# A change to a kernel

A Trainium2 kernel in raw Bass. Each change is traced through the code before it is run; then its result is given, and at the end why.

## The inputs

From the reference program:

~~~python
kernel_name = 'mk_adaln_d1_jaxref_r2_e56152'
_drawn_inputs = setup_inputs
def setup_inputs(seed: int=0):
    np.random.seed(seed)
    _w = jnp.asarray
    def _L0_attn_setup():
        import jax, jax.numpy as jnp
        import numpy as np
        EPS = 1e-12
        key = jax.random.key(seed)
        k1, k2 = jax.random.split(key)
        b, n, d = (4, 2048, 512)
        x = jax.random.normal(k1, (b, n, d), dtype=jnp.float32)
        W_qkva = jax.random.normal(k2, (3 * d, d), dtype=jnp.float32) * 0.02
        gamma = jnp.ones((d,), dtype=jnp.float32)
        return {'x': x, 'W_qkva': W_qkva, 'gamma': gamma}
    _L0_attn_in = _L0_attn_setup()
    def _L0_ffn_setup():
        import jax, jax.numpy as jnp
        import numpy as np
        BLOCK = 16
        _GRID = jnp.array([0.0, 0.5, 1.0, 1.5, 2.0, 3.0, 4.0, 6.0], dtype=jnp.float32)
        _MID = jnp.array([0.25, 0.75, 1.25, 1.75, 2.5, 3.5, 5.0], dtype=jnp.float32)
        def fp4_quant_dequant(x):
            shape = x.shape
            xb = x.reshape(shape[:-1] + (shape[-1] // BLOCK, BLOCK))
            scale = jnp.max(jnp.abs(xb), axis=-1, keepdims=True) / 6.0
            scale = jnp.maximum(scale, jnp.float32(1e-12))
            xn = xb / scale
            idx = jnp.searchsorted(_MID, jnp.abs(xn))
            q = _GRID[idx] * jnp.sign(xn) * scale
            return q.reshape(shape)
        def fp4_linear(x, w):
            xq = fp4_quant_dequant(x)
            wq = fp4_quant_dequant(w)
            return jnp.einsum('bsk,nk->bsn', xq, wq)
        key = jax.random.key(seed)
        k1, k2, k3, k4 = jax.random.split(key, 4)
        H, I = (512, 1408)
        x = jax.random.normal(k1, (4, 2048, H), dtype=jnp.float32)
        w_gate = jax.random.normal(k2, (I, H), dtype=jnp.float32) * 0.02
        w_up = jax.random.normal(k3, (I, H), dtype=jnp.float32) * 0.02
        w_down = jax.random.normal(k4, (H, I), dtype=jnp.float32) * 0.02
        return {'x': x, 'w_gate': w_gate, 'w_up': w_up, 'w_down': w_down}
    _L0_ffn_in = _L0_ffn_setup()
    _L0_c = _w((lambda *s: np.random.randn(*s).astype(np.float32) * 0.05)(2, 512))
    _L0_wmod = _w((lambda *s: np.random.randn(*s).astype(np.float32) * 0.05)(512, 6 * 512) * 512 ** (-0.5))
    _d = {'L0_attn_x': _L0_attn_in['x'], 'L0_attn_W_qkva': _L0_attn_in['W_qkva'], 'L0_attn_gamma': _L0_attn_in['gamma'], 'L0_ffn_w_gate': _L0_ffn_in['w_gate'], 'L0_ffn_w_up': _L0_ffn_in['w_up'], 'L0_ffn_w_down': _L0_ffn_in['w_down'], 'L0_c': _L0_c, 'L0_wmod': _L0_wmod}
    _x0 = _d['L0_attn_x']
    _d['L0_attn_x'] = jax.random.normal(jax.random.fold_in(jax.random.key(seed), 1), (2, 4096, 512), dtype=_x0.dtype)
    del _x0
    return _d
def setup_inputs(seed=0):
    import zlib
    import numpy as np
    out = dict(_drawn_inputs(seed))
    spreads = {'L0_attn_gamma': (1.0, 0.6)}
    factors = {'L0_ffn_w_gate': 2.689}
    for name, (base, spread) in spreads.items():
        noise = np.random.default_rng([zlib.crc32(name.encode()), seed]).standard_normal(out[name].shape)
        drawn = base * np.exp(spread * noise) if base else spread * noise
        out[name] = jnp.asarray(drawn.astype(out[name].dtype))
    for name, factor in factors.items():
        out[name] = (out[name] * factor).astype(out[name].dtype)
    return out
~~~

## The kernel

This version passes the check below. Parts that the changes do not touch are left out, as marked.

~~~python
from contextlib import ExitStack
import concourse.bass as bass
from concourse import mybir
ALU = mybir.AluOpType
ACT = mybir.ActivationFunctionType
AX = mybir.AxisListType
F32 = mybir.dt.float32
F16 = mybir.dt.float16
BF16 = mybir.dt.bfloat16
I32 = mybir.dt.int32
P = 128
LN_EPS = 1e-5
NORM_EPS = 1e-12
SCALE_EPS = 1e-12
BLOCK = 16
# ... lines 16 to 19 left out
MAGIC = 1.5 * 2.0 ** 22
UNDER_ONE = 1.0 - 2.0 ** -22
TO_STEP = 2.0 ** 22
def adaln_block_kernel(nc, x, w_qkva, gamma, w_gate, w_up, w_down, c, w_mod, out):
    B, S, D = x.shape
    F = w_gate.shape[0]
    KD = D // P
    KF = F // P
    GT = 512
    NJ = GT // P
# ... lines 30 to 33 left out
    CHUNKS = [(s, min(GT, F - s)) for s in range(0, F, GT)]
    NC = len(CHUNKS)
    NBX, NBF = D // BLOCK, F // BLOCK
# ... lines 37 to 43 left out
    out_tile = out.rearrange("b (t p) d -> (b t) p d", p=P)
    with ExitStack() as ctx:
        def sb(name, shape, dt=F32):
            return ctx.enter_context(nc.sbuf_tensor(name, shape, dt))
        def sem(name):
            return ctx.enter_context(nc.semaphore(name))
# ... lines 50 to 53 left out
        wd_hi, wd_lo = (t[:, :].rearrange("p (k n) -> p k n", k=KF) for t in wd_flat)
# ... lines 55 to 65 left out
        def col(name, n=1):
            if name not in cols:
                cols[name] = (sum(k for _, k in cols.values()), n)
            at, n = cols[name]
# ... lines 70 to 77 left out
        bank = [ctx.enter_context(nc.psum_tensor(f"bank{n}", [P, 512], F32)) for n in range(8)]
        LEAD = 3
        def wait(eng, s, value):
            if not (isinstance(value, int) and value <= 0):
                eng.wait_ge(s, value)
# ... lines 83 to 117 left out
        decay = [view(GT) for _ in range(2)]
# ... lines 119 to 122 left out
        uT[0] = view(KD * GT).bitcast(F16).rearrange("p (h j k t) -> p h j k t", h=2, j=NJ, k=KD)
        state = [view(GT) for _ in range(CH)]
# ... lines 125 to 166 left out
        ROWS = ((1, one_ca, 1.0), (0, sa, 0.0), (4, one_cb, 1.0), (3, sbb, 0.0), (5, gb, 0.0))
# ... lines 168 to 172 left out
        def spread_row(eng, n, loaded):
            eng.dma_start(ROWS[n][1][:, :, :], mod_dram[n].unsqueeze(0).broadcast_to([P, B, D])).then_inc(loaded, 16)
        assert KF == (B - 1) * NG + LEAD and CH == NG - LEAD - 1
# ... lines 176 to 178 left out
        def w_turns(i, kind):
            if kind == "gate, up":
                return [(w_half[:, half, w * D:(w + 1) * D], dst[:, :, bass.ds(i * P + w * F, P)])
                        for half, dst in enumerate((wgu_hi, wgu_lo)) for w in range(2)]
            return [(w_half[:, half, k0 * P:k1 * P], dst[:, k0:k1, bass.ds((i - KF) * P, P)])
                    for half, dst in enumerate((wd_hi, wd_lo)) for k0, k1 in ((0, KF // 2), (KF // 2, KF))]
        def w_width(kind):
            return 2 * D if kind == "gate, up" else F
# ... lines 187 to 195 left out
        s_h = [view(NBF) for _ in range(2)]
        r_h, sn_h = view(NBF), [view(NBF) for _ in range(2)]
        assert used[0] <= ARENA - 3 * NJ * D
        used[0] = ARENA - 3 * NJ * D
        gated = [view(D) for _ in range(2)]
        used[0] = ARENA - 2 * NJ * D
        h = [view(F) for _ in range(2)]
        x_res = [view(D) for _ in range(2)]
        used[0] = 0
        h_half = [view(F).bitcast(F16).rearrange("p (h d) -> p h d", h=2) for _ in range(2)]
        hT = [view(F).bitcast(F16).rearrange("p (h k t) -> p h k t", h=2, k=KF) for _ in range(2)]
        used[0] = 4 * NJ * D
        t_h, step_h = view(F), view(F).bitcast(BF16)[:, 0:F]
        BN, MEAN, VAR, RSTD, MR, SMAX, TWO_P, PH, DSC, HK = (slice(0, 6), slice(6, 7), slice(7, 8), slice(8, 9),
# ... lines 210 to 221 stand in the diff
        xq_amax_ready, xq_scale_ready, xq_recip_ready = sem("xq_amax_ready"), sem("xq_scale_ready"), sem("xq_recip_ready")
        xq_y_ready, xq_step_ready = sem("xq_y_ready"), sem("xq_step_ready")
        xq_sum_ready, xq_grid_ready, xq_minus_scale_ready = sem("xq_sum_ready"), sem("xq_grid_ready"), sem("xq_minus_scale_ready")
        xq_ready, x_hi_ready, x_lo_ready = sem("xq_ready"), sem("x_hi_ready"), sem("x_lo_ready")
        gate_ready, up_ready, silu_gate_ready = sem("gate_ready"), sem("up_ready"), sem("silu_gate_ready")
        hidden_ready, hq_amax_ready, hq_scale_ready = sem("hidden_ready"), sem("hq_amax_ready"), sem("hq_scale_ready")
        hq_recip_ready, hq_largest_ready, hq_two_over_p_ready = sem("hq_recip_ready"), sem("hq_largest_ready"), sem("hq_two_over_p_ready")
        hq_p_ready, hq_y_ready, hq_step_ready = sem("hq_p_ready"), sem("hq_y_ready"), sem("hq_step_ready")
        hq_sum_ready, hq_grid_ready = sem("hq_sum_ready"), sem("hq_grid_ready")
        hq_factor_ready, hq_minus_scale_ready, hq_ready = sem("hq_factor_ready"), sem("hq_minus_scale_ready"), sem("hq_ready")
        down_scale_ready, h_hi_ready, h_lo_ready = sem("down_scale_ready"), sem("h_hi_ready"), sem("h_lo_ready")
        down_ready, gated_ready, x2_ready = sem("down_ready"), sem("gated_ready"), sem("x2_ready")
        with nc.Block() as block:
            @block.sync
            def _(sp):
# ... lines 237 to 255 left out
                def turn_u(i, p):
                    sp.wait_ge(u_lo_ready, NJ * (i + 1))
                    wait(sp, q_ready, CH * (i - 1))
                    sp.nop(nofuse=True)
# ... lines 260 to 272 left out
                for half, raw in enumerate(raw_down):
                    load_maximum(raw, w_down[half * D // 2:(half + 1) * D // 2], 2)
# ... lines 275 to 281 left out
                def group(i, p, b, first, last, kind):
                    if b == B - 1 and last:
# ... lines 284 to 288 left out
                    if kind:
                        wait(sp, w_lo_ready, i)
# ... lines 291 to 293 left out
                        else:
                            sp.dma_start(w_raw[:, 0:D], w_down_tile[i - KF][:, 0:D]).then_inc(w_loaded, 16)
                            sp.dma_start(w_raw[:, D:F], w_down_tile[i - KF][:, D:F]).then_inc(w_loaded, 16)
                    if not (isinstance(i, int) and i + 2 >= NGA):
                        sp.wait_ge(ssq_ready, NJ * (i + 1))
                        sp.dma_start(xs[p], x_group[i + 2]).then_inc(xs_loaded[p], 16)
                    if not (b == 0 and first):
# ... lines 301 to 304 left out
                    if not (b == B - 1 and last):
                        turn_u(i + 1, 1 - p)
                    if kind:
                        sp.wait_ge(w_lo_ready, i + 1)
                        sp.nop(nofuse=True)
                        for src, dst in w_turns(i, kind):
                            sp.dma_start(dst, src, transpose=True).then_inc(wT_loaded, 16)
                def turn_x(i, p):
                    sp.wait_ge(x_lo_ready, i + 1)
                    sp.nop(nofuse=True)
                    wait(sp, up_ready, NC * (i - 1))
                    sp.nop(nofuse=True)
                    sp.dma_start(xT[p].rearrange("p h k t -> p (h k) t"), x_half[p].rearrange("p h d -> p (h d)"),
                                 transpose=True).then_inc(xT_loaded[p], 16)
                def turn_h(i, p):
                    sp.wait_ge(h_lo_ready, i + 1)
                    sp.nop(nofuse=True)
                    wait(sp, down_ready, i - 1)
# ... lines 323 to 328 stand in the diff
                def store(i, p):
                    sp.wait_ge(x2_ready, i + 1)
                    sp.dma_start(out_tile[i], gated[p]).then_inc(out_stored[p], 16)
                def slot(i, p):
                    static = isinstance(i, int)
                    if not (static and i < 0):
                        turn_h(i, p)
                    if not (static and i + 3 >= NTA):
                        turn_x(i + 3, 1 - p)
                    if not (static and i + 6 >= NTA):
                        load_normalised(i + 6, p)
                    if not (static and i < 1):
                        store(i - 1, 1 - p)
                    if not (static and i + 1 >= NTA):
                        load_residual(i + 1, 1 - p)
# ... lines 344 to 347 left out
                sp.wait_ge(x1_ready, NJ * NGA)
                sp.dma_start(x1_group[NGA - 1], xr).then_inc(x1_stored, 16)
                sp.wait_ge(x1_stored, 16 * NGA)
                for t in range(-1, 3):
                    slot(t, t % 2)
# ... lines 353 to 361 stand in the diff
            def _(pool):
                pool.memset(ident[:, :], 0.0).then_inc(ident_zero, 1)
                for t, value in ((minus_half, -0.5), (minus_one, -1.0), (ln_eps, LN_EPS),
                                 (h_minus, -(2.0 ** (H_BITS - 1))), (spare, 1.0)):
                    pool.memset(t[:, :], value).then_inc(ident_zero, 1)
# ... lines 367 to 372 left out
                def adaln(i, p, b, after_shift=None):
                    pool.wait_ge(mv_ready, NJ * (i + 1))
                    pool.tensor_tensor(rstd[:, p, :], mv[:, p, :, 1], ln_eps[:, 0:NJ], ALU.add).then_inc(var_ready, 1)
# ... lines 376 to 383 left out
                    for j in range(NJ):
# ... lines 385 to 387 left out
                        pool.tensor_tensor(u[:, j, :], u[:, j, :], sa[:, b, :], ALU.add).then_inc(h_ready, 1)
# ... lines 389 to 398 left out
                def w_scales(i, kind):
                    pool.wait_ge(w_r_ready, i + 1)
                    if kind == "gate, up":
                        s = w_s[:, 0:2 * NBX].rearrange("p (w n) -> p w n", w=2)
                        k = col("w_minus_k", 3)[:, 0:2].unsqueeze(2).broadcast_to([P, 2, NBX])
                    else:
                        s, k = w_s, col("w_minus_k", 3)[:, 2:3].broadcast_to([P, NBF])
                    pool.tensor_tensor(s, s, k, ALU.mult).then_inc(w_sn_ready, 1)
                def w_dequantise(i, kind):
# ... lines 408 to 410 left out
                    w = w_raw[:, 0:n].rearrange("p (b k) -> p b k", k=BLOCK)
                    pool.tensor_tensor(w, w, w_s[:, 0:n // BLOCK].unsqueeze(2).broadcast_to([P, n // BLOCK, BLOCK]),
                                       ALU.mult).then_inc(w_dq_ready, 1)
                def group(i, p, b, first, last, kind):
                    start = b == 0 and first
                    if not (b == B - 1 and last):
                        adaln(i + 1, 1 - p, b + last)
# ... lines 418 to 426 left out
                def ffn_shifts(i, p):
                    st = fst[:, p, :]
                    pool.wait_ge(f_mv_ready, i + 1)
                    pool.tensor_tensor(st[:, RSTD], st[:, VAR], ln_eps[:, 0:1], ALU.add).then_inc(f_var_ready, 1)
# ... lines 431 to 436 left out
                def ffn_adaln(i, p, b):
# ... lines 438 to 440 left out
                    pool.tensor_tensor(xn[p], xn[p], sbb[:, b, :], ALU.add).then_inc(f_adaln_ready, 1)
                def xq(i, p, b):
                    pool.wait_ge(xq_scale_ready, i + 1)
                    pool.tensor_tensor(sn_x[p], s_x[p], col("x_minus_k", B)[:, b:b + 1].broadcast_to([P, NBX]),
# ... lines 445 to 447 left out
                    pool.tensor_tensor(xn[p].rearrange("p (b k) -> p b k", k=BLOCK),
                                       xn[p].rearrange("p (b k) -> p b k", k=BLOCK),
                                       sn_x[p].unsqueeze(2).broadcast_to([P, NBX, BLOCK]), ALU.mult).then_inc(xq_ready, 1)
                def h_scales(i, p):
                    pool.wait_ge(hq_two_over_p_ready, i + 1)
                    wait(pool, hq_ready, i - 1)
                    pool.tensor_tensor(fst[:, p, HK], fst[:, p, TWO_P], h_minus[:, 0:1], ALU.mult).then_inc(hq_factor_ready, 1)
                    pool.wait_ge(hq_factor_ready, i + 1)
                    pool.tensor_tensor(sn_h[p], s_h[p], fst[:, p, HK].broadcast_to([P, NBF]),
                                       ALU.mult).then_inc(hq_minus_scale_ready, 1)
                    pool.wait_ge(hq_p_ready, i + 1)
                    wait(pool, gated_ready, i - 1)
                    pool.tensor_tensor(fst[:, p, DSC], fst[:, p, PH], col("down_scale"), ALU.mult).then_inc(down_scale_ready, 1)
                def ffn_add_x(i, p):
                    pool.wait_ge(gated_ready, i + 1)
                    wait(pool, x_res_loaded[p], 8 * (i - p) + 16)
                    pool.tensor_tensor(gated[p], gated[p], x_res[p], ALU.add).then_inc(x2_ready, 1)
# ... lines 465 to 473 left out
                def tile(i, p, b, first, last, b3, b4):
                    if b4 is not None:
                        ffn_shifts(i + 4, p)
                    h_scales(i, p)
                    if b3 is not None:
# ... lines 479 to 488 stand in the diff
                act.activation(silu_c[:, :, :].rearrange("p k b -> p b k"),
                               bank[3][:, 0:B * KD].rearrange("p (b k) -> p b k", b=B), ACT.Silu).then_inc(silu_ready, 1)
                def apply(i, p):
                    act.wait_ge(shift_ready, i + 1)
                    wait(act, xs_loaded[p], 8 * (i - p) + 16)
                    wait(act, u_lo_ready, NJ * i)
                    for j in range(NJ):
                        act.activation(u[:, j, :], xs[p][:, j, :], ACT.Identity, scale=rstd[:, p, j:j + 1],
# ... lines 497 to 502 left out
                def u_hi(i, p):
                    act.wait_ge(rnorm_ready, i + 1)
                    wait(act, uT_loaded[1 - p], 8 * (i + p))
                    for j in range(NJ):
                        act.activation(u_half[:, 0, j, :], u[:, j, :], ACT.Copy,
                                       scale=rnorm[:, p, j:j + 1]).then_inc(u_hi_ready, 1)
                def decays(i, m):
                    act.wait_ge(a_ready, CH * i + m + 1)
                    wait(act, state_ready, CH * i + m - 1)
                    act.activation(decay[m % 2], a_bank[m % 2][:, :], ACT.Sigmoid,
                                   scale=col("qkva_scale")).then_inc(decay_ready, 1)
                def w_steps(i, kind):
                    act.wait_ge(w_y_ready, i + 1)
                    wait(act, wT_loaded, 16 * W_TURNS * i)
                    n = w_width(kind)
                    act.activation(w_step[:, 0:n], w_raw[:, 0:n], ACT.Abs, scale=TO_STEP).then_inc(w_step_ready, 1)
                def w_hi(i, kind):
                    act.wait_ge(w_dq_ready, i + 1)
                    n = w_width(kind)
                    act.activation(w_half[:, 0, 0:n], w_raw[:, 0:n], ACT.Copy).then_inc(w_hi_ready, 1)
                act.wait_ge(gamma_scaled, 1)
                for n in range(KD * 3):
# ... lines 525 to 528 left out
                    act.activation(wq_hi[:, k, part * D:(part + 1) * D], bank[4 + n % 4][:, :], ACT.Copy,
                                   scale=col("gamma_q", KD)[:, k:k + 1]).then_inc(wq_hi_ready, 1)
                squares(0, 0)
                u_hi(0, 0)
                def ffn_apply(i, p):
                    act.wait_ge(f_shift_ready, i + 1)
                    wait(act, x_in_loaded[p], 8 * (i - p) + 16)
                    wait(act, x_lo_ready, i - 1)
                    act.activation(xn[p], xn_in[p], ACT.Identity, scale=fst[:, p, RSTD],
                                   bias=fst[:, p, MR]).then_inc(f_xhat_ready, 1)
                def steps_of_x(i, p):
                    act.wait_ge(xq_y_ready, i + 1)
                    wait(act, xq_grid_ready, i)
                    act.activation(step_x, xn[p], ACT.Abs, scale=TO_STEP).then_inc(xq_step_ready, 1)
                def x_hi(i, p):
                    act.wait_ge(xq_ready, i + 1)
                    wait(act, xT_loaded[p], 8 * (i - p))
                    act.activation(x_half[p][:, 0, :], xn[p], ACT.Copy).then_inc(x_hi_ready, 1)
                def silu(i, p, b, n):
                    at, w = CHUNKS[n]
                    act.wait_ge(gate_ready, NC * i + n + 1)
                    if n == 0:
# ... lines 551 to 564 stand in the diff
                    def weights(at):
                        if kind and at == step_at:
                            w_steps(i, kind)
                        if kind and at == hi_at:
                            w_hi(i, kind)
# ... lines 570 to 593 left out
                        ffn_apply(3, 1)
                    weights(3)
                act.wait_ge(ffn_rows_kept, 16 * (NROW - NMIX))
                groups(act, group)
                steps_of_x(2, 0)
# ... lines 599 to 604 stand in the diff
                        steps_of_x(i + 3, 1 - p)
                    steps_of_h(i, p)
                    if not (b == B - 1 and last):
                        silu(i + 1, 1 - p, b + last, 0)
                    if b4 is not None:
                        ffn_apply(i + 4, p)
                    if b3 is not None:
                        x_hi(i + 3, 1 - p)
                    h_hi(i, p)
                tiles(act, tile)
            @block.tensor
            def _(pe):
# ... lines 617 to 619 left out
                def modulation(n):
# ... lines 621 to 623 left out
                    for k in range(KD):
                        last = pe.matmul(bank[n % 3][0:B, :], silu_c[:, k, :], wmod[:, ROWS[n][0], k, :],
                                         start=(k == 0), stop=(k == KD - 1))
                    last.then_inc(mod_ready, 1)
# ... lines 628 to 631 left out
                for n in range(KD * 3):
# ... lines 633 to 635 left out
                    for m in range(CH):
                        last = pe.transpose(bank[4 + n % 4][:, m * P:(m + 1) * P],
                                            wq_nat[:, part * CH + m, k * P:(k + 1) * P], ident[:, :])
                    last.then_inc(wq_turned, 1)
                pe.wait_ge(wmod_loaded[2], 16)
                pe.wait_ge(max_ready, 1)
                for m in range(CH):
                    for k in range(KD):
                        last = pe.matmul(bank[3][:, m * B:(m + 1) * B], wmod[:, 2, k, m * P:(m + 1) * P], silu_c[:, k, :],
                                         start=(k == 0), stop=(k == KD - 1))
                last.then_inc(ga_turned, 1)
# ... lines 647 to 650 left out
                def product(i, p, m, part, dst, ready):
                    at = slice(part * D + m * P, part * D + (m + 1) * P)
                    n = 0
                    for k in range(KD):
                        for w, half in ((wq_hi, 0), (wq_hi, 1), (wq_lo, 0)):
                            last = pe.matmul(dst[m % 2][:, :].rearrange("p (j t) -> p j t", j=NJ), w[:, k, at],
                                             uT[p][:, half, :, k, :],
                                             start=(n == 0), stop=(n == 3 * KD - 1))
                            n += 1
                    last.then_inc(ready, 1)
                def product_a(i, p, m):
                    if m == 0:
                        wait(pe, uT_loaded[p], 8 * (i - p) + 16)
                    wait(pe, mix_ready, CH * i + m - 1)
# ... lines 665 to 669 left out
                def turn_mix(i, p, js):
                    for j in js:
                        if j == 0:
                            pe.wait_ge(mix_ready, CH * (i + 1))
                        wait(pe, x1_ready, NJ * i + j - 1)
                        for m in range(CH):
                            last = pe.transpose(t_bank[j % 2][:, m * P:(m + 1) * P], mixT[p][:, m, j * P:(j + 1) * P],
                                                ident[:, :])
                        last.then_inc(mix_turned, 1)
                def group(i, p, b, first, last, kind):
# ... lines 680 to 682 left out
                    if not (b == 0 and first):
# ... lines 684 to 686 left out
                    if not (b == 0 and first):
# ... lines 688 to 694 left out
                def ffn_product(i, p, n, part, dst, ready):
                    at, w = CHUNKS[n]
                    cut = slice(part * F + at, part * F + at + w)
                    m = 0
                    for k in range(KD):
                        for half, wt in ((0, wgu_hi), (0, wgu_lo), (1, wgu_hi)):
                            last = pe.matmul(dst[n][:, 0:w], xT[p][:, half, k, :], wt[:, k, cut],
                                             start=(m == 0), stop=(m == 3 * KD - 1))
                            m += 1
                    last.then_inc(ready, 1)
                def gate_up(i, p, n):
                    if n == 0:
                        wait(pe, xT_loaded[p], 8 * (i - p) + 16)
                    wait(pe, hidden_ready, NC * (i - 1) + n + 1)
                    ffn_product(i, p, n, 0, g_bank, gate_ready)
                    ffn_product(i, p, n, 1, up_bank, up_ready)
                def down(i, p):
                    if isinstance(i, int) and i == 0:
                        pe.wait_ge(x1_ready, NJ * NGA)
                    wait(pe, hT_loaded[p], 8 * (i - p) + 16)
                    wait(pe, gated_ready, i - 1)
                    m = 0
                    for k in range(KF):
                        for half, wt in ((0, wd_hi), (0, wd_lo), (1, wd_hi)):
                            last = pe.matmul(d_bank[p][:, :], hT[p][:, half, k, :], wt[:, k, :],
# ... lines 720 to 740 stand in the diff
                def then(ins):
                    step[0] += 1
                    ins.then_inc(setup_step, 1)
                    dve.wait_ge(setup_step, step[0])
                def stats(i, p):
                    wait(dve, xs_loaded[p], 8 * (i - p) + 16)
                    wait(dve, shift_ready, i - 1)
# ... lines 748 to 752 left out
                def u_lo(i, p):
                    for j in range(NJ):
                        dve.wait_ge(u_hi_ready, NJ * i + j + 1)
                        dve.scalar_tensor_tensor(u_half[:, 1, j, :], u[:, j, :], rnorm[:, p, j:j + 1], u_half[:, 0, j, :],
                                                 ALU.mult, ALU.subtract).then_inc(u_lo_ready, 1)
                def copy_row(n):
                    part, _, add = ROWS[n]
                    dve.wait_ge(mod_ready, n + 1)
                    dve.tensor_scalar(mod_row(part), bank[n % 3][0:B, :], add, None, ALU.add).then_inc(mod_copied, 1)
# ... lines 762 to 765 left out
                def keep_away(g, tmp):
# ... lines 767 to 769 left out
                    then(dve.scalar_tensor_tensor(g, g, -1.0, tmp, ALU.add, ALU.mult))
# ... lines 771 to 773 left out
                dve.tensor_reduce(col("q_part", 2)[:, 1:2], gamma_col[:, :], AX.X, ALU.max,
# ... lines 775 to 778 left out
                dve.tensor_reduce(col("q_part", 2)[:, 0:1], wq_nat, AX.XY, ALU.max,
# ... lines 780 to 794 left out
                for n in range(KD * 3):
                    k, part = n // 3, n % 3
                    at = slice(part * D, (part + 1) * D)
                    dve.wait_ge(wq_hi_ready, n + 1)
                    dve.scalar_tensor_tensor(wq_lo[:, k, at], bank[4 + n % 4][:, :], col("gamma_q", KD)[:, k:k + 1],
                                             wq_hi[:, k, at], ALU.mult, ALU.subtract).then_inc(wq_split, 1)
# ... lines 801 to 805 left out
                def weight_max(w, raw):
                    dve.wait_ge(raw_loaded[min(w, 2)], 16 if w < 2 else 32)
                    dve.tensor_reduce(col("w_part", 4)[:, w:w + 1], raw, AX.X, ALU.max,
# ... lines 809 to 825 left out
                def finish_modulation():
                    dve.wait_ge(ffn_rows_loaded, 16 * (NROW - NMIX))
                    then(dve.tensor_reduce(col("cb_max", B), one_cb[:, :, :], AX.X, ALU.max, apply_absolute_value=True))
                    then(dve.tensor_reduce(col("sb_max", B), sbb[:, :, :], AX.X, ALU.max, apply_absolute_value=True))
                    then(dve.scalar_tensor_tensor(col("x_bound", B), col("cb_max", B), float(D) ** 0.5 * (1 + 2.0 ** -10),
                                                  col("sb_max", B), ALU.mult, ALU.add))
# ... lines 832 to 843 left out
                def mix(i, p, b, m, first):
                    dve.wait_ge(decay_ready, CH * i + m + 1)
                    dve.wait_ge(kv_ready, CH * i + m + 1)
                    dve.tensor_tensor_scan(state[m], decay[m % 2], kv_bank[m % 2][:, :],
                                           0.0 if first else state[m][:, GT - 1:GT],
                                           ALU.mult, ALU.add).then_inc(state_ready, 1)
                    dve.wait_ge(state_ready, CH * i + m + 1)
                    dve.wait_ge(q_ready, CH * i + m + 1)
                    wait(dve, mix_turned, NJ * (i - 1))
                    dve.scalar_tensor_tensor(mixT[p][:, m, :], q_bank[m % 2][:, :], ga[:, m, b:b + 1], state[m],
                                             ALU.mult, ALU.mult).then_inc(mix_ready, 1)
                def add_x(i, js):
                    for j in js:
                        if j == 0:
                            wait(dve, xr_loaded, 16 * (i + 1))
                        dve.wait_ge(mix_turned, NJ * i + j + 1)
                        dve.tensor_tensor(xr[:, j, :], t_bank[j % 2][:, :], xr[:, j, :], ALU.add).then_inc(x1_ready, 1)
                def w_blocks(n):
                    return w_raw[:, 0:n].rearrange("p (b k) -> p b k", k=BLOCK)
                def w_normalise(i, kind):
                    n = w_width(kind)
                    nb = n // BLOCK
                    dve.wait_ge(w_loaded, 32 * (i + 1))
                    wait(dve, w_dq_ready, i)
                    dve.tensor_reduce(w_s[:, 0:nb], w_blocks(n), AX.X, ALU.max,
                                      apply_absolute_value=True).then_inc(w_amax_ready, 1)
                    dve.wait_ge(w_amax_ready, i + 1)
                    dve.tensor_scalar(w_s[:, 0:nb], w_s[:, 0:nb], 1.0 / 6.0, SCALE_EPS, ALU.mult,
                                      ALU.max).then_inc(w_s_ready, 1)
                    dve.wait_ge(w_s_ready, i + 1)
                    dve.reciprocal(w_r[:, 0:nb], w_s[:, 0:nb]).then_inc(w_r_ready, 1)
                    dve.wait_ge(w_r_ready, i + 1)
                    dve.scalar_tensor_tensor(w_blocks(n), w_blocks(n), UNDER_ONE,
                                             w_r[:, 0:nb].unsqueeze(2).broadcast_to([P, nb, BLOCK]),
                                             ALU.mult, ALU.mult).then_inc(w_y_ready, 1)
                def w_round(i, kind):
                    n = w_width(kind)
                    dve.wait_ge(w_step_ready, i + 1)
                    dve.scalar_tensor_tensor(w_raw[:, 0:n], w_step[:, 0:n], MAGIC, w_raw[:, 0:n], ALU.max,
                                             ALU.add).then_inc(w_t_ready, 1)
                    dve.wait_ge(w_t_ready, i + 1)
                    dve.scalar_tensor_tensor(w_raw[:, 0:n], w_step[:, 0:n], MAGIC, w_raw[:, 0:n], ALU.max,
                                             ALU.subtract).then_inc(w_n_ready, 1)
                def w_lo(i, kind):
                    dve.wait_ge(w_hi_ready, i + 1)
                    n = w_width(kind)
                    dve.tensor_tensor(w_half[:, 1, 0:n], w_raw[:, 0:n], w_half[:, 0, 0:n], ALU.subtract).then_inc(w_lo_ready, 1)
                def ffn_stats(i, p):
                    st = fst[:, p, :]
                    wait(dve, x_in_loaded[p], 8 * (i - p) + 16)
                    wait(dve, f_xhat_ready, i - 1)
# ... lines 895 to 897 left out
                def blocks(t):
                    return t.rearrange("p (b k) -> p b k", k=BLOCK)
                def x_max(i, p):
                    dve.wait_ge(f_adaln_ready, i + 1)
                    wait(dve, xq_minus_scale_ready, i - 1)
                    dve.tensor_reduce(s_x[p], blocks(xn[p]), AX.X, ALU.max,
                                      apply_absolute_value=True).then_inc(xq_amax_ready, 1)
                def x_scale(i, p):
                    dve.wait_ge(xq_amax_ready, i + 1)
                    dve.tensor_scalar(s_x[p], s_x[p], 1.0 / 6.0, SCALE_EPS, ALU.mult, ALU.max).then_inc(xq_scale_ready, 1)
                def x_recip(i, p):
                    dve.wait_ge(xq_scale_ready, i + 1)
                    dve.reciprocal(r_x, s_x[p]).then_inc(xq_recip_ready, 1)
                def x_y(i, p):
                    dve.wait_ge(xq_recip_ready, i + 1)
                    dve.scalar_tensor_tensor(blocks(xn[p]), blocks(xn[p]), UNDER_ONE,
                                             r_x.unsqueeze(2).broadcast_to([P, NBX, BLOCK]),
                                             ALU.mult, ALU.mult).then_inc(xq_y_ready, 1)
                def x_magic(i, p):
                    dve.wait_ge(xq_step_ready, i + 1)
                    dve.scalar_tensor_tensor(t_x, step_x, MAGIC, xn[p], ALU.max, ALU.add).then_inc(xq_sum_ready, 1)
                def x_round(i, p):
                    dve.wait_ge(xq_sum_ready, i + 1)
                    dve.scalar_tensor_tensor(xn[p], step_x, MAGIC, t_x, ALU.max, ALU.subtract).then_inc(xq_grid_ready, 1)
# ... lines 922 to 924 left out
                def x_lo(i, p):
                    dve.wait_ge(x_hi_ready, i + 1)
                    dve.tensor_tensor(x_half[p][:, 1, :], xn[p], x_half[p][:, 0, :], ALU.subtract).then_inc(x_lo_ready, 1)
                def hidden(i, p, b, n):
                    at, w = CHUNKS[n]
                    dve.wait_ge(silu_gate_ready, NC * i + n + 1)
# ... lines 931 to 951 stand in the diff
                    dve.tensor_scalar(st[:, TWO_P].bitcast(I32), st[:, SMAX].bitcast(I32), EXPONENT, EXPONENT,
# ... lines 953 to 977 stand in the diff
                    wait(dve, out_stored[p], 8 * (i - p))
                    dve.scalar_tensor_tensor(gated[p], d_bank[p][:, :], fst[:, p, DSC], gb[:, b, :],
                                             ALU.mult, ALU.mult).then_inc(gated_ready, 1)
                def first_stats(i):
                    ffn_stats(i, i % 2)
                    dve.wait_ge(f_bn_ready, i + 1)
                    ffn_mean_var(i, i % 2)
                def group(i, p, b, first, last, kind):
                    more, start = not (b == B - 1 and last), b == 0 and first
                    two_more = not (isinstance(i, int) and i + 2 >= NGA)
                    times = W_LATE.get(i, W_TIMES) if isinstance(i, int) else W_TIMES
                    def weights(at):
                        for step, when in ((w_normalise, times[0]), (w_round, times[2]), (w_lo, times[4])):
                            if kind and at == when:
                                step(i, kind)
                    weights(-1)
                    mix(i, p, b, 0, first)
# ... lines 995 to 1005 left out
                    mix(i, p, b, 1, first)
# ... lines 1007 to 1018 left out
                    mix(i, p, b, 2, first)
# ... lines 1020 to 1026 left out
                    mix(i, p, b, 3, first)
                    if two_more:
                        mean_var(i + 2, p)
                    if not more:
                        x_lo(1, 1)
                        first_stats(3)
                        quantise_x(2, 0)
# ... lines 1034 to 1042 stand in the diff
                    if isinstance(i, int) and i == 0:
                        add_x(NGA - 1, (2, 3))
                    hidden(i, p, b, 2)
                    def x_step(step):
                        if b3 is not None:
                            step(i + 3, 1 - p)
                    h_max(i, p)
                    if b4 is not None:
                        ffn_stats(i + 4, p)
                    x_step(x_max)
                    h_scale(i, p)
                    x_step(x_scale)
                    if b4 is not None:
                        ffn_mean_var(i + 4, p)
                    h_recip(i, p)
                    x_step(x_recip)
                    h_largest(i, p)
                    x_step(x_y)
                    h_power(i, p)
                    h_y(i, p)
                    x_step(x_magic)
                    x_step(x_round)
                    h_magic(i, p)
                    if not (b == B - 1 and last):
                        hidden(i + 1, 1 - p, b + last, 0)
# ... lines 1068 to 1078 stand in the diff
def kernel(**inputs):
    import numpy as _np
    import concourse.bacc as _bacc
    from concourse import mybir as _mybir
    from concourse.bass_utils import run_bass_kernel_spmd as _run
# ... lines 1084 to 1089 left out
    for i, (shape, dtype) in enumerate(_OUTS):
# ... lines 1091 to 1096 left out
~~~

## The check

Each version is built for the chip and then run in the instruction-level simulator with its race detector on. The run must end, and the outputs must be finite and agree with the reference within bounds. A version can fail by a data race, a semaphore race, a deadlock, NaN or inf, wrong values, a read of memory that it has not written, or a refusal by the build. The simulator fills memory that was never written with NaN and refuses most reads of bytes that still belong to an earlier tile. The race detector takes semaphore waits and drains, with what follows from them, as order. Queue order serves between TensorE's matmuls and transposes, except in the row-tile case below; on another engine it does not order a compute instruction's write after an earlier compute instruction's read, whatever the distance. It also counts as data races, when nothing orders them, two engines on one PSUM bank and 32-partition quadrant, reads included; two matmuls from different row tiles of one tiling mode into one bank and quadrant; and two Pool instructions in which different Q7 cores both read or both write the same 16 partitions, the cores being counted from each operand's start partition. A wait on an engine's compute instruction covers its earlier compute instructions. Most reads of SBUF or PSUM bytes last written under another tensor's name are refused, padding included.

## Change 1, to the kernel above

~~~diff
--- before.py
+++ after.py
@@ -210,12 +210,15 @@
                                                          slice(9, 10), slice(10, 11), slice(11, 12), slice(12, 13),
                                                          slice(13, 14), slice(14, 15))
         NTA = B * NT
+        LAST = NTA - 1
+        H_PARTS = ((0, 2 * GT), (2 * GT, F))
         g_bank, up_bank, d_bank = [bank[n] for n in (0, 4, 1)], [bank[n] for n in (2, 5, 3)], bank[6:8]
         x_in_loaded = [sem(f"x_in_loaded{p}") for p in range(2)]
         x_res_loaded = [sem(f"x_res_loaded{p}") for p in range(2)]
         out_stored = [sem(f"out_stored{p}") for p in range(2)]
         xT_loaded = [sem(f"xT_loaded{p}") for p in range(2)]
         hT_loaded = [sem(f"hT_loaded{p}") for p in range(2)]
+        last_hi_loaded, last_lo_loaded = sem("last_hi_loaded"), sem("last_lo_loaded")
         f_bn_ready, f_mv_ready, f_var_ready = sem("f_bn_ready"), sem("f_mv_ready"), sem("f_var_ready")
         f_rstd_ready, f_mr_ready, f_shift_ready = sem("f_rstd_ready"), sem("f_mr_ready"), sem("f_shift_ready")
         f_xhat_ready, f_cb_ready, f_adaln_ready = sem("f_xhat_ready"), sem("f_cb_ready"), sem("f_adaln_ready")
@@ -323,6 +326,15 @@
                     sp.nop(nofuse=True)
                     sp.dma_start(hT[p].rearrange("p h k t -> p (h k) t"), h_half[p].rearrange("p h d -> p (h d)"),
                                  transpose=True).then_inc(hT_loaded[p], 16)
+                def turn_last():
+                    wait(sp, down_ready, LAST - 1)
+                    sp.nop(nofuse=True)
+                    for half, done, loaded in ((0, h_hi_ready, last_hi_loaded), (1, h_lo_ready, last_lo_loaded)):
+                        for n, (c0, c1) in enumerate(H_PARTS):
+                            sp.wait_ge(done, LAST + 1 + n)
+                            sp.nop(nofuse=True)
+                            sp.dma_start(hT[1][:, half, c0 // P:c1 // P, :], h_half[1][:, half, c0:c1],
+                                         transpose=True).then_inc(loaded, 16)
                 def load_residual(i, p):
                     wait(sp, x2_ready, i - 1)
                     sp.dma_start(x_res[p], x1_tile[i]).then_inc(x_res_loaded[p], 16)
@@ -353,9 +365,14 @@
                 with sp.Fori(3, NTA - 7, 2) as i:
                     slot(i, 1)
                     slot(i + 1, 0)
-                for t in range(NTA - 7, NTA):
+                for t in range(NTA - 7, LAST - 1):
                     slot(t, t % 2)
-                store(NTA - 1, 1)
+                turn_h(LAST - 1, 0)
+                turn_last()
+                store(LAST - 2, 1)
+                load_residual(LAST, 1)
+                store(LAST - 1, 0)
+                store(LAST, 1)
                 for p in range(2):
                     sp.wait_ge(out_stored[p], 8 * NTA)
             @block.gpsimd
@@ -479,10 +496,11 @@
                         xq(i + 3, 1 - p, b3)
                     if b4 is not None:
                         ffn_adaln(i + 4, p, b4)
-                    if not (isinstance(i, int) and i < 1):
+                    if not (isinstance(i, int) and (i < 1 or i >= LAST - 1)):
                         ffn_add_x(i - 1, 1 - p)
                 tiles(pool, tile)
-                ffn_add_x(NTA - 1, 1)
+                ffn_add_x(LAST - 2, 1)
+                ffn_add_x(LAST - 1, 0)
             @block.scalar
             def _(act):
                 act.wait_ge(vec_turned, 1)
@@ -551,14 +569,14 @@
                         wait(act, h_lo_ready, i - 1)
                     act.activation(h[p][:, at:at + w], g_bank[n][:, 0:w], ACT.Silu,
                                    scale=col("gate_scale", B)[:, b:b + 1]).then_inc(silu_gate_ready, 1)
-                def h_hi(i, p):
-                    act.wait_ge(hq_ready, i + 1)
+                def h_hi(i, p, n=0, cut=slice(0, F)):
+                    act.wait_ge(hq_ready, i + 1 + n)
                     wait(act, hT_loaded[p], 8 * (i - p))
-                    act.activation(h_half[p][:, 0, :], h[p], ACT.Copy).then_inc(h_hi_ready, 1)
-                def steps_of_h(i, p):
-                    act.wait_ge(hq_y_ready, i + 1)
+                    act.activation(h_half[p][:, 0, cut], h[p][:, cut], ACT.Copy).then_inc(h_hi_ready, 1)
+                def steps_of_h(i, p, n=0, cut=slice(0, F)):
+                    act.wait_ge(hq_y_ready, i + 1 + n)
                     wait(act, hq_grid_ready, i)
-                    act.activation(step_h, h[p], ACT.Abs, scale=TO_STEP).then_inc(hq_step_ready, 1)
+                    act.activation(step_h[:, cut], h[p][:, cut], ACT.Abs, scale=TO_STEP).then_inc(hq_step_ready, 1)
                 def group(i, p, b, first, last, kind):
                     more = not (b == B - 1 and last)
                     step_at, hi_at = W_LATE.get(i, W_TIMES)[1::2] if isinstance(i, int) else W_TIMES[1::2]
@@ -599,6 +617,13 @@
                 silu(0, 0, 0, 0)
                 x_hi(2, 0)
                 def tile(i, p, b, first, last, b3, b4):
+                    if b == B - 1 and last:
+                        for n, (c0, c1) in enumerate(H_PARTS):
+                            silu(i, p, b, n + 1)
+                            steps_of_h(i, p, n, slice(c0, c1))
+                        for n, (c0, c1) in enumerate(H_PARTS):
+                            h_hi(i, p, n, slice(c0, c1))
+                        return
                     silu(i, p, b, 1)
                     silu(i, p, b, 2)
                     if b3 is not None:
@@ -720,21 +745,34 @@
                                              start=(m == 0), stop=(m == 3 * KF - 1))
                             m += 1
                     last.then_inc(down_ready, 1)
+                def down_last():
+                    pe.wait_ge(last_hi_loaded, 16 * len(H_PARTS))
+                    pe.wait_ge(gated_ready, LAST - 1)
+                    for k in range(KF):
+                        for wt in (wd_hi, wd_lo):
+                            pe.matmul(d_bank[1][:, :], hT[1][:, 0, k, :], wt[:, k, :],
+                                      start=(k == 0 and wt is wd_hi), stop=False)
+                    pe.wait_ge(last_lo_loaded, 16 * len(H_PARTS))
+                    for k in range(KF):
+                        last = pe.matmul(d_bank[1][:, :], hT[1][:, 1, k, :], wd_hi[:, k, :],
+                                         start=False, stop=(k == KF - 1))
+                    last.then_inc(down_ready, 1)
                 pe.wait_ge(wT_loaded, 16 * W_TURNS * (NGA - 1))
                 pe.wait_ge(mix_ready, CH * NGA - 1)
                 def tile(i, p, b, first, last, b3, b4):
                     gate_up(i, p, 0)
                     if isinstance(i, int) and i == 0:
                         turn_mix(NGA - 1, 1, (0, 1))
-                    if not (isinstance(i, int) and i < 2):
+                    if not (isinstance(i, int) and (i < 2 or i == LAST)):
                         down(i - 2, p)
                     gate_up(i, p, 1)
                     if isinstance(i, int) and i == 0:
                         turn_mix(NGA - 1, 1, (2, 3))
                     gate_up(i, p, 2)
                 tiles(pe, tile)
-                down(NTA - 2, 0)
-                down(NTA - 1, 1)
+                down(LAST - 2, 1)
+                down(LAST - 1, 0)
+                down_last()
             @block.vector
             def _(dve):
                 step = [0]
@@ -931,21 +969,27 @@
                     dve.wait_ge(up_ready, NC * i + n + 1)
                     dve.scalar_tensor_tensor(h[p][:, at:at + w], up_bank[n][:, 0:w], col("up_scale", B)[:, b:b + 1],
                                              h[p][:, at:at + w], ALU.mult, ALU.mult).then_inc(hidden_ready, 1)
-                def h_max(i, p):
-                    dve.wait_ge(hidden_ready, NC * (i + 1))
+                WHOLE = slice(0, F)
+                def h_blocks(cut):
+                    return slice(cut.start // BLOCK, cut.stop // BLOCK)
+                def h_max(i, p, n=0, cut=WHOLE):
+                    dve.wait_ge(hidden_ready, NC * (i + 1) if cut.stop == F else NC * i + cut.stop // GT)
                     wait(dve, hq_minus_scale_ready, i - 1)
-                    dve.tensor_reduce(s_h[p], blocks(h[p]), AX.X, ALU.max,
+                    dve.tensor_reduce(s_h[p][:, h_blocks(cut)], blocks(h[p][:, cut]), AX.X, ALU.max,
                                       apply_absolute_value=True).then_inc(hq_amax_ready, 1)
-                def h_scale(i, p):
-                    dve.wait_ge(hq_amax_ready, i + 1)
-                    dve.tensor_scalar(s_h[p], s_h[p], 1.0 / 6.0, SCALE_EPS, ALU.mult, ALU.max).then_inc(hq_scale_ready, 1)
-                def h_largest(i, p):
-                    dve.wait_ge(hq_scale_ready, i + 1)
+                def h_scale(i, p, n=0, cut=WHOLE):
+                    nb = h_blocks(cut)
+                    dve.wait_ge(hq_amax_ready, i + 1 + n)
+                    dve.tensor_scalar(s_h[p][:, nb], s_h[p][:, nb], 1.0 / 6.0, SCALE_EPS, ALU.mult,
+                                      ALU.max).then_inc(hq_scale_ready, 1)
+                def h_largest(i, p, n=0):
+                    dve.wait_ge(hq_scale_ready, i + 1 + n)
                     wait(dve, down_scale_ready, i - 1)
                     dve.tensor_reduce(fst[:, p, SMAX], s_h[p], AX.X, ALU.max).then_inc(hq_largest_ready, 1)
-                def h_recip(i, p):
-                    dve.wait_ge(hq_scale_ready, i + 1)
-                    dve.reciprocal(r_h, s_h[p]).then_inc(hq_recip_ready, 1)
+                def h_recip(i, p, n=0, cut=WHOLE):
+                    nb = h_blocks(cut)
+                    dve.wait_ge(hq_scale_ready, i + 1 + n)
+                    dve.reciprocal(r_h[:, nb], s_h[p][:, nb]).then_inc(hq_recip_ready, 1)
                 def h_power(i, p):
                     st = fst[:, p, :]
                     dve.wait_ge(hq_largest_ready, i + 1)
@@ -953,25 +997,31 @@
                                       ALU.bitwise_and, ALU.bitwise_xor).then_inc(hq_two_over_p_ready, 1)
                     dve.tensor_scalar(st[:, PH].bitcast(I32), st[:, SMAX].bitcast(I32), EXPONENT, None,
                                       ALU.bitwise_and).then_inc(hq_p_ready, 1)
-                def h_y(i, p):
-                    dve.wait_ge(hq_recip_ready, i + 1)
-                    dve.scalar_tensor_tensor(blocks(h[p]), blocks(h[p]), UNDER_ONE,
-                                             r_h.unsqueeze(2).broadcast_to([P, NBF, BLOCK]),
+                def h_y(i, p, n=0, cut=WHOLE):
+                    nb = h_blocks(cut)
+                    dve.wait_ge(hq_recip_ready, i + 1 + n)
+                    dve.scalar_tensor_tensor(blocks(h[p][:, cut]), blocks(h[p][:, cut]), UNDER_ONE,
+                                             r_h[:, nb].unsqueeze(2).broadcast_to([P, nb.stop - nb.start, BLOCK]),
                                              ALU.mult, ALU.mult).then_inc(hq_y_ready, 1)
-                def h_magic(i, p):
-                    dve.wait_ge(hq_step_ready, i + 1)
-                    dve.scalar_tensor_tensor(t_h, step_h, MAGIC, h[p], ALU.max, ALU.add).then_inc(hq_sum_ready, 1)
-                def h_round(i, p):
-                    dve.wait_ge(hq_sum_ready, i + 1)
-                    dve.scalar_tensor_tensor(h[p], step_h, MAGIC, t_h, ALU.max, ALU.subtract).then_inc(hq_grid_ready, 1)
-                def h_quantised(i, p):
-                    dve.wait_ge(hq_grid_ready, i + 1)
+                def h_magic(i, p, n=0, cut=WHOLE):
+                    dve.wait_ge(hq_step_ready, i + 1 + n)
+                    dve.scalar_tensor_tensor(t_h[:, cut], step_h[:, cut], MAGIC, h[p][:, cut], ALU.max,
+                                             ALU.add).then_inc(hq_sum_ready, 1)
+                def h_round(i, p, n=0, cut=WHOLE):
+                    dve.wait_ge(hq_sum_ready, i + 1 + n)
+                    dve.scalar_tensor_tensor(h[p][:, cut], step_h[:, cut], MAGIC, t_h[:, cut], ALU.max,
+                                             ALU.subtract).then_inc(hq_grid_ready, 1)
+                def h_quantised(i, p, n=0, cut=WHOLE):
+                    nb = h_blocks(cut)
+                    dve.wait_ge(hq_grid_ready, i + 1 + n)
                     dve.wait_ge(hq_minus_scale_ready, i + 1)
-                    dve.tensor_tensor(blocks(h[p]), blocks(h[p]), sn_h[p].unsqueeze(2).broadcast_to([P, NBF, BLOCK]),
+                    dve.tensor_tensor(blocks(h[p][:, cut]), blocks(h[p][:, cut]),
+                                      sn_h[p][:, nb].unsqueeze(2).broadcast_to([P, nb.stop - nb.start, BLOCK]),
                                       ALU.mult).then_inc(hq_ready, 1)
-                def h_lo(i, p):
-                    dve.wait_ge(h_hi_ready, i + 1)
-                    dve.tensor_tensor(h_half[p][:, 1, :], h[p], h_half[p][:, 0, :], ALU.subtract).then_inc(h_lo_ready, 1)
+                def h_lo(i, p, n=0, cut=WHOLE):
+                    dve.wait_ge(h_hi_ready, i + 1 + n)
+                    dve.tensor_tensor(h_half[p][:, 1, cut], h[p][:, cut], h_half[p][:, 0, cut],
+                                      ALU.subtract).then_inc(h_lo_ready, 1)
                 def gate_out(i, p, b):
                     dve.wait_ge(down_ready, i + 1)
                     dve.wait_ge(down_scale_ready, i + 1)
@@ -1034,9 +1084,31 @@
                     weights(3)
                 groups(dve, group)
                 dve.wait_ge(wT_loaded, 16 * W_TURNS * (NGA - 1))
+                def last_tile():
+                    at = [(n, slice(c0, c1)) for n, (c0, c1) in enumerate(H_PARTS)]
+                    for n, cut in at:
+                        hidden(LAST, 1, B - 1, n + 1)
+                        h_max(LAST, 1, n, cut)
+                        h_scale(LAST, 1, n, cut)
+                        h_recip(LAST, 1, n, cut)
+                        if cut.stop == F:
+                            h_largest(LAST, 1, n)
+                            h_power(LAST, 1)
+                        h_y(LAST, 1, n, cut)
+                    for n, cut in at:
+                        h_magic(LAST, 1, n, cut)
+                        h_round(LAST, 1, n, cut)
+                    for n, cut in at:
+                        h_quantised(LAST, 1, n, cut)
+                    gate_out(LAST - 2, 1, B - 1)
+                    for n, cut in at:
+                        h_lo(LAST, 1, n, cut)
                 hidden(0, 0, 0, 0)
                 x_lo(2, 0)
                 def tile(i, p, b, first, last, b3, b4):
+                    if b == B - 1 and last:
+                        last_tile()
+                        return
                     if isinstance(i, int) and i == 0:
                         add_x(NGA - 1, (0, 1))
                     hidden(i, p, b, 1)
@@ -1068,11 +1140,15 @@
                     h_round(i, p)
                     h_quantised(i, p)
                     x_step(x_lo)
-                    if not (b == 0 and first):
+                    if not (b == 0 and first or isinstance(i, int) and i == LAST - 1):
                         gate_out(i - 1, 1 - p, b - first)
                     h_lo(i, p)
                 tiles(dve, tile)
-                gate_out(NTA - 1, 1, B - 1)
+                gate_out(LAST - 1, 0, B - 1)
+                gate_out(LAST, 1, B - 1)
+                dve.wait_ge(x_res_loaded[1], 8 * (LAST - 1) + 16)
+                dve.wait_ge(gated_ready, LAST + 1)
+                dve.tensor_tensor(gated[1], gated[1], x_res[1], ALU.add).then_inc(x2_ready, 1)
 _INS = ['L0_attn_x', 'L0_attn_W_qkva', 'L0_attn_gamma', 'L0_ffn_w_gate', 'L0_ffn_w_up', 'L0_ffn_w_down', 'L0_c',
         'L0_wmod']
 _OUTS = [((2, 4096, 512), 'float32')]
~~~

### Trace

**1. Hunks in order.**
- Names: `LAST`, `H_PARTS`, and semaphores `last_hi_loaded` and `last_lo_loaded`.
- SP: `turn_last` transposes `h_half[1]` into `hT[1]` in four DMAs. The tail of slots is rewritten by hand.
- Pool: `ffn_add_x` is skipped in tiles 62 and 63. Adds for 61 and 62 follow the loop, and the add for 63 leaves Pool.
- ACT: `h_hi` and `steps_of_h` take a part. The last tile has its own order.
- PE: `down_last` uses `d_bank[1]`. `down(61)` moves after the loop.
- DVE: the `h_*` steps, `h_largest` and `h_power` apart, take a part, touching `h`, `s_h`, `sn_h`, `r_h`, `t_h`, `step_h` and `h_half`. `last_tile` is new, `gate_out(61)` moves into it, and a final `tensor_tensor` on `gated[1]` increments `x2_ready`.

**2. Constants.** B = 2 and S = 4096 give NTA = 64, so LAST = 63 with parity 1. F = 1408, so the chunks are 512, 512 and 384, and NC = 3. `H_PARTS` is (0,1024) and (1024,1408), which is 64 and 24 blocks of 16, or 8 and 3 column groups of 128. No part cuts a block.

**3. Do the DVE parts wait on the right counts?** Chunk 0 of tile 63 is done in tile 62 by `hidden(i + 1, 1 - p, b + last, 0)`.
- `h_max` for part 0 waits 3·63 + 1024//512 = 191, which is chunks 0 and 1. Part 1 waits 192.
- `hq_amax_ready`, `hq_scale_ready`, `hq_recip_ready` and `hq_y_ready` each stand at 63 after tile 62 and reach 64 and 65, matching `i + 1 + n`.
- `h_largest` runs only after part 1, waiting for 65. A wait on a DVE instruction covers earlier DVE ones, so all 88 scales are written.

`h_recip` part 1 writes `r_h[:, 64:88]`, and `h_y` part 0 reads columns 0 to 63. These are disjoint. The counts close.

**4. Can ACT and DVE block each other?** ACT issues silu 1, steps 0, silu 2, steps 1. Steps 0 waits `hq_y_ready` 64, which DVE gives after chunk 1 without needing silu 2. DVE then waits for silu 2, which ACT issues after steps 0. There is no cycle.

`step_h` is free because `wait(act, hq_grid_ready, i)` asks for 63, the end of `h_round(62)`. `t_h` is free because `h_magic` waits for that ACT step. `h_round` part 0 waits `hq_sum_ready` 64, so the read of `h` by `h_magic` is over before the write.

**5. Does Pool close a cycle through `gate_out(61)`?** `h_scales(63)` gives `hq_minus_scale_ready` 64 before it waits `gated_ready` 62. DVE needs only the former for `h_quantised`, and then issues `gate_out(61)`, which lifts `gated_ready` to 62. Pool then writes DSC of parity 1 after `gate_out(61)` has read it. This is closed by `wait(pool, gated_ready, i - 1)`.

**6. SP and PE tail.** Slots 57 to 61 run; `turn_x` ends at 63 in slot 60 and `load_residual(62,0)` is in slot 61. Then come `turn_h(62)` and `turn_last`.
- `turn_last` waits `down_ready` 62, so `down(61)` has finished reading `hT[1]`.
- `down(61)` needs `hT_loaded[1]` 8·60+16 = 496, which is 31 odd turns, and `gated_ready` 60. Neither depends on `turn_last`.
- `gate_out(61)` waits `out_stored[1]` 480, through tile 59, stored in slot 60. So `h_lo(63)` after it can run.
- `h_hi_ready` and `h_lo_ready` reach 64 and 65, as `LAST + 1 + n` asks.

The tail does not deadlock. Each part of `h_half[1]` is overwritten only after `hT_loaded[1]` 496, the end of turn 61.

**7. Transposes and `down_last`.** The DMAs go [128,1024] to [128,8,128] and [128,384] to [128,3,128], on one SP queue and with 2-byte data. The Trainium skill's DMA page makes the plain DMA transpose HWDGE-only and warns about two streams; here there is one. Each new semaphore is awaited at 32, both DMAs in full.

In `down_last` only the first matmul has start set. It then adds 11·2 − 1 products and 11 more, the three terms of `down`. The overwrite of bank 7 waits `gated_ready` 62, the read by `gate_out(61)`. `down_ready` goes 63 to 64. This closes.

**8. `x2_ready` now has two producers.** Pool increments for tiles 0 to 62, reaching 63:
`pool.tensor_tensor(gated[p], gated[p], x_res[p], ALU.add).then_inc(x2_ready, 1)`
DVE increments once for tile 63:
`dve.tensor_tensor(gated[1], gated[1], x_res[1], ALU.add).then_inc(x2_ready, 1)`

SP reads it at `store(62,0)`: `sp.wait_ge(x2_ready, i + 1)`, so 63. With 62 already counted, is the 63rd increment always Pool's add of tile 62?

**9. What DVE's add waits for.**
- `x_res_loaded[1]` 8·62+16 = 512 is the load of residual 63. SP issues it after `x2_ready` 62, which is Pool's add of tile 61. It comes before `store(62,0)`, so it says nothing of add 62.
- `gated_ready` 64 is `gate_out(63)`. That waits `down_ready` 64 and `down_scale_ready` 64; Pool's `h_scales(63)` precedes both adds in Pool's program. It also waits `out_stored[1]` 496, the store of tile 61, again add 61 only.
- `down_last` waits on the transposes and `gated_ready` 62, not on `x2_ready` 63.

Nothing in this set follows Pool's add of tile 62, which itself waits `gated_ready` 63 and `x_res_loaded[0]` 512. Once `gate_out(62)` has finished, Pool's add and DVE's `gate_out(63)` plus add run independently.

**10. Consequence.** If DVE is first, SP sees 63 and stores `gated[0]` before or during Pool's add for tile 62. If Pool is first, the data are right, yet the wait at 63 can still be met by either increment. The wait at 64 for `store(63,1)` needs both and is sound. In the old code one engine made every increment of this semaphore.

**11. Remaining places.** The `out_stored` totals are 32 stores of 16 per parity, or 512, as awaited. `x_res[1]` is reloaded for 63 only after add 61 via `x2_ready` 62. The final DVE add waits for `gate_out(63)` by `gated_ready` 64, so its read is ordered. No new operand is illegal: both inputs are SBUF on DVE.

**12. Weighing.** Counts, buffers, banks and queue cycles close. The single fault is the shared `x2_ready`: unordered Pool and DVE increments stand before the wait for 63. The order is missing on every schedule. Actual stale data need an unusual one, since Pool has the whole of `gate_out(63)` as slack. The forecast is a semaphore race on `x2_ready` at `store(LAST - 1, 0)`; a data race on `gated[0]` is only its possible consequence.

Verdict before the run: it fails with a semaphore race (chance of passing: 8 in 100).

### Result

The version failed with a semaphore race.

~~~text
SemaphoreRace: DVE (I-11180) increments semaphore 229:x2_ready from 63 to 64 and is not ordered after SP (I-802)'s wait for it >= 63, which can be met by Pool (I-2093) (incremented it to 63) and also by this update: on hardware the wait may pass after either.
~~~

## Trying a fix

Steps 8 to 10 found it: SP's wait for `x2_ready` at 63 is `store(LAST - 1, 0)`, Pool's 63rd increment is the add of tile 62, and DVE's increment to 64 follows neither. DVE must wait for Pool's 63; one line there protects every SP wait on this semaphore.

~~~diff
--- before.py
+++ after.py
@@ -1149,4 +1149,5 @@
                 dve.wait_ge(x_res_loaded[1], 8 * (LAST - 1) + 16)
                 dve.wait_ge(gated_ready, LAST + 1)
+                dve.wait_ge(x2_ready, LAST)
                 dve.tensor_tensor(gated[1], gated[1], x_res[1], ALU.add).then_inc(x2_ready, 1)
 _INS = ['L0_attn_x', 'L0_attn_W_qkva', 'L0_attn_gamma', 'L0_ffn_w_gate', 'L0_ffn_w_up', 'L0_ffn_w_down', 'L0_c',
~~~

Only Pool can supply the 63 that DVE now awaits, so DVE's increment follows every increment counted by SP's waits for 62 and 63; the wait for 64 needs both engines. Pool's add of tile 62 needs `gate_out(62)`, already issued on DVE, and the residual load of slot 61, so no cycle forms. No semaphore or memory is added. The remaining risk is a hidden fault in the split transposes or the tail's left-out loop. Chance of passing: 90 in 100.

The patched version passed the check.

The run confirms that the added wait removes the semaphore race and that no further fault shows in the check; the patched version was not run on a chip. It cures the fault: DVE's increment now follows the 63 that Pool made. The cause's "DVE must wait for Pool's 63" is too strong, since a semaphore of DVE's own would also do. The patch gives up the overlap of Pool's add of tile 62 with DVE's closing add. No other place needs mending.

## Why change 1 failed

An increment that a wait for at least a count did not count is safe when it is ordered after that wait, or after the increments that the wait counted. The message applies this rule. Before the change Pool's own order supplied the second form. The patched line supplies it across the two engines.

A chip could be harmed by the unpatched version: the Trainium skill's architecture overview says engines run in parallel and synchronize only through semaphores, so with DVE first SP may store `gated[0]` without its residual. That schedule was not run.

The trace in hindsight. The forecast was right. Step 8 put the deciding question, step 9 settled it by following both DVE waits back to Pool's add of tile 61, and step 10 picked out the wait that the message names. Step 10 also rightly cleared the wait for 64, since 63 Pool increments plus one from DVE are all needed. Recounted, 512, 496 and 480 hold.

The patched version keeps the split parts, the four transposes and `down_last`, so its pass bears out the conclusions of steps 3 to 7 in the simulator. The trace named the possible data race on `gated[0]` only as a consequence, and the patched version shows none.

To carry over. When a change gives a counted semaphore an increment from another engine, check each wait for at least a count on that semaphore that does not count the new increment: the increment is safe when it is ordered after that wait or after the increments that the wait counted; otherwise a semaphore of its own is one cure.
